# A change to a kernel

A Trainium2 kernel in raw Bass. Each change is traced through the code before it is run; then its result is given, and at the end why.

## The inputs

From the reference program:

~~~python
kernel_name = 'mk_audio_tower_d1_tok_aud1d1024_r4_da87fd'
~~~

The reference program's inputs, by name, type and shape:

~~~text
x: float32 [32, 1024]
L0_tok_W_h: float32 [512, 32]
L0_tok_b_h: float32 [512]
L0_tok_W_o: float32 [256, 512]
L0_tok_b_o: float32 [256]
L0_tok_W_r: float32 [256, 32]
L0_tok_b_r: float32 [256]
L0_attn_Wq: float32 [16, 16]
L0_attn_Wk: float32 [16, 16]
L0_attn_Wv: float32 [16, 16]
L0_attn_W_out: float32 [256, 256]
L0_attn_b_out: float32 [256]
L0_ffn_w_freq_real: float32 [256, 256]
L0_ffn_w_freq_imag: float32 [256, 256]
L0_ffn_bias: float32 [256]
~~~

## The kernel

This version passes the check below. Parts that the changes do not touch are left out, as marked.

~~~python
from contextlib import ExitStack
import concourse.bass as bass
import numpy as np
from concourse import mybir
F32 = mybir.dt.float32
BF16 = mybir.dt.bfloat16
F32R = mybir.dt.float32r
ALU = mybir.AluOpType
ACT = mybir.ActivationFunctionType
AX_X = mybir.AxisListType.X
P = 128
BATCH, LENGTH = 32, 1024
PATCH = 16
TOK = LENGTH // PATCH
TERMS = 6
TERM = PATCH + 1
STACK = TERMS * TERM
HID = 512
NC = HID // P
D = 256
HEADS, HD = 16, 16
T = BATCH * TOK // P
GROUP = 4
HALF = D // P
QUADS = 4
EPS = 1e-5
# ... lines 27 to 47 left out
FOLDED = np.concatenate([np.arange(P), [P], np.arange(D - 1, P, -1)])
def audio_tower_kernel(nc, a, out):
    with ExitStack() as ctx:
        def sb(name, shape, dtype=F32):
            return ctx.enter_context(nc.sbuf_tensor(name, shape, dtype))
        def sem(name):
            return ctx.enter_context(nc.semaphore(name))
        ident = sb("ident", [P, P])
        ident16 = sb("ident16", [P, P], BF16)
        blocks = sb("blocks", [P, P])
# ... lines 58 to 60 left out
        bh = sb("bh", [P, NC])
        br = sb("br", [P, HALF])
        bo = sb("bo", [P, HALF])
        wf_raw = sb("wf_raw", [P, NC + HALF, 2 * PATCH])
        wb = sb("wb", [P, NC + HALF, TERM])
        wb_rest = [sb(f"wb_rest{i}", [P, NC + HALF, TERM]) for i in range(2)]
        w_terms = sb("w_terms", [P, NC + HALF, P], BF16)
        w_termsT = sb("w_termsT", [P, (NC + HALF) * P], BF16)
        wr_termsT = sb("wr_termsT", [P, D], BF16)
        wo_raw = sb("wo_raw", [P, HALF, HID])
        wout_raw = sb("wout_raw", [P, HALF, D])
        wo_hi = sb("wo_hi", [P, NC, D], F32R)
        wo_lo = sb("wo_lo", [P, NC, D], F32R)
        woutT = sb("woutT", [P, HALF, D])
        wqk = sb("wqk", [HD, 3, HD])
        wrep = sb("wrep", [HD, 3, P])
        erep = sb("erep", [HD, P])
        score_w = sb("score_w", [P, P])
        score_hi = sb("score_hi", [P, P], F32R)
        score_lo = sb("score_lo", [P, P], F32R)
        wv_blocks = sb("wv_blocks", [P, P])
# ... lines 82 to 94 left out
        xs = sb("xs", [P, T, PATCH])
        x_rest = [sb(f"x_rest{i}", [P, T, PATCH]) for i in range(2)]
        x_terms = sb("x_terms", [P, T, P], BF16)
        x_termsT = sb("x_termsT", [P, T * P], BF16)
# ... lines 99 to 110 left out
        xblk = [sb(f"xblk{i}", [P, 2, D]) for i in range(2)]
# ... lines 112 to 119 left out
        max_terms = sb("max_terms", [P, QUADS, 32], F32R)
# ... lines 121 to 139 left out
        bank = [ctx.enter_context(nc.psum_tensor(f"bank{i}", [P, 512], F32)) for i in range(8)]
        bank16 = [b[:].bitcast(BF16) for b in bank]
        HID_BANK, MIX_BANK = (0, 1), (6, 5)
        WO_BANK = (2, 3, 4, 5)
        VALUE_BANK, HALFWAY_BANK, MIXW_BANK = 2, 3, 7
        X_BANK, PV_BANK, MAX_BANK, PROJ_BANK = 4, 5, 6, 7
        FREQ_BANK, SIDE_BANK, QUERY_BANK = PROJ_BANK, MAX_BANK, X_BANK
        b_loaded = sem("b_loaded")
        x_loaded, w_loaded, wo_loaded = sem("x_loaded"), sem("w_loaded"), sem("wo_loaded")
        ident_loaded, att_loaded, wout_loaded, freq_loaded, bias_loaded = (
            sem("ident_loaded"), sem("att_loaded"), sem("wout_loaded"), sem("freq_loaded"), sem("bias_loaded"))
        const_set, wb_set, ident16_set = sem("const_set"), sem("wb_set"), sem("ident16_set")
        w_placed, w_rest_set, x_placed, x_rest_set = (
            sem("w_placed"), sem("w_rest_set"), sem("x_placed"), sem("x_rest_set"))
        x_late_copied = sem("x_late_copied")
        w_turned, w_copied, x_turned, x_copied = sem("w_turned"), sem("w_copied"), sem("x_turned"), sem("x_copied")
        wo_turned, wo_copied = sem("wo_turned"), sem("wo_copied")
        reps_set, small_done, small_copied = sem("reps_set"), sem("small_done"), sem("small_copied")
        wout_turned, wout_copied, value_done, value_copied = (
            sem("wout_turned"), sem("wout_copied"), sem("value_done"), sem("value_copied"))
# ... lines 160 to 164 left out
        hi_done, lo_done, wo_split = sem("hi_done"), sem("lo_done"), sem("wo_split")
# ... lines 166 to 171 left out
        score_led, score_split = sem("score_led"), sem("score_split")
# ... lines 173 to 189 left out
        x_tok = a["x"].rearrange("b (n f) -> (b n) f", f=PATCH).rearrange("(t p) f -> p t f", p=P)
        out_tok = out.rearrange("b n d -> (b n) d").rearrange("(t p) d -> p t d", p=P)
        def tile_of(tensor, t):
            return tensor[:, bass.ds(t, 1), :].rearrange("p o n -> p (o n)")
        def first(t, n):
            return isinstance(t, int) and t < n
        def at(i, n):
            return isinstance(i, int) and i == n
        def has(t):
            return not isinstance(t, int) or 0 <= t < T
        X_SLOTS = (slice(0, 3), slice(3, 5), slice(5, 6))
        W_SLOTS = (slice(1, 6, 2), slice(2, 5, 2), slice(0, 1))
        x_slots = x_terms[:, :, 0:STACK].rearrange("p t (n f) -> p t n f", f=TERM)
        w_slots = w_terms[:, :, 0:STACK].rearrange("p c (n f) -> p c n f", f=TERM)
        block = ctx.enter_context(nc.Block())
        @block.sync
        def _(sp):
            sp.dma_start(xs[:], x_tok).then_inc(x_loaded, 16)
            sp.dma_start(bh[:], a["b_h"].rearrange("(p c) -> p c", p=P)).then_inc(b_loaded, 16)
            sp.dma_start(br[:], a["b_r"].rearrange("(p c) -> p c", p=P)).then_inc(b_loaded, 16)
            sp.dma_start(bo[:], a["b_o"].rearrange("(p c) -> p c", p=P)).then_inc(b_loaded, 16)
            sp.dma_start(ident[:], a["identity"]).then_inc(ident_loaded, 16)
            sp.dma_start(wo_raw[:], a["W_o"].rearrange("(c p) i -> p c i", p=P)).then_inc(wo_loaded, 16)
            for i, name in enumerate(("Wq", "Wk", "Wv")):
                sp.dma_start(wqk[:, i, :], a[name]).then_inc(att_loaded, 16)
            sp.dma_start(blocks[:], a["head_blocks"]).then_inc(att_loaded, 16)
            sp.dma_start(parity[:], a["parity"]).then_inc(att_loaded, 16)
            sp.dma_start(minus_raw[:], a["minus_rows"]).then_inc(att_loaded, 16)
            sp.dma_start(pair_ones[:], a["pair_ones"]).then_inc(att_loaded, 16)
            sp.dma_start(wout_raw[:], a["W_out"].rearrange("(c p) i -> p c i", p=P)).then_inc(wout_loaded, 16)
            sp.dma_start(bout_bc[:], a["b_out"].partition_broadcast(P)).then_inc(bias_loaded, 16)
            for name, dst in (("wr", fr), ("wi", fi)):
                sp.dma_start(dst[:], a[name].rearrange("(c p) n -> p c n", p=P)).then_inc(freq_loaded, 16)
            sp.dma_start(cosine[:], a["cosine"]).then_inc(freq_loaded, 16)
            sp.dma_start(sine[:], a["sine"]).then_inc(freq_loaded, 16)
            sp.dma_start(fbias_bc[:], a["bias"].partition_broadcast(P)).then_inc(bias_loaded, 16)
            def store(t):
                sp.wait_ge(y_set, t + 1)
                sp.dma_start(out_tok[:, t, :], y[t % 2][:]).then_inc(y_stored[t % 2], 16)
            def place_crossed(t):
                sp.wait_ge(xh_set, t + 1)
                if t >= 2:
                    sp.wait_ge(pv_done, t - 1)
                for b in range(2):
                    e = 1 - b
                    sp.dma_start(
                        xblk[t % 2][TOK * e:TOK * e + TOK, b, :].rearrange("p (g e d) -> p g e d", e=2, d=HD)[:, :, e, :],
                        xh[t % 2][TOK * b:TOK * b + TOK, :].rearrange("p (g e d) -> p g e d", e=2, d=HD)[:, :, e, :]
                    ).then_inc(xblk_crossed[t % 2], 16)
            sp.wait_ge(const_set, 8)
# ... lines 240 to 246 left out
            for par in range(2):
                sp.wait_ge(y_stored[par], 16 * (T // 2))
        @block.scalar
        def _(act):
            act.dma_start(wf_raw[:, 0:NC, :], a["W_h"].rearrange("(p c) f -> p c f", p=P)).then_inc(w_loaded, 16)
            act.dma_start(wf_raw[:, NC:, :], a["W_r"].rearrange("(p c) f -> p c f", p=P)).then_inc(w_loaded, 16)
            act.wait_ge(const_set, 1)
            nc.scalar.activation(warm[:], half_neg[:, 0:1], ACT.Silu)
            act.wait_ge(x_loaded, 16)
            for part, src in enumerate((xs, *x_rest)):
                n = X_SLOTS[part].stop - X_SLOTS[part].start
                if part > 0:
                    act.wait_ge(x_rest_set, part)
                nc.scalar.activation(x_slots[:, :, X_SLOTS[part], 0:PATCH],
                                     src[:].unsqueeze(2).to_broadcast([P, T, n, PATCH]), ACT.Copy).then_inc(x_placed, 1)
            for g in range(2):
                act.wait_ge(x_turned, g + 1)
                nc.scalar.activation(x_termsT[:, g * HID:(g + 1) * HID], bank16[6 + g][:, 0:HID],
                                     ACT.Copy).then_inc(x_copied, 1)
            def wo_leading(chunks):
                for c in chunks:
                    act.wait_ge(wo_turned, c + 1)
                    nc.scalar.activation(wo_hi[:, c, :], bank[WO_BANK[c]][:, 0:D], ACT.Copy).then_inc(wo_copied, 1)
            def silu(t, par):
                act.wait_ge(hid_done, t + 1)
                if not first(t, 2):
                    act.wait_ge(mix_done, t - 1)
                nc.scalar.activation(hid_hi[:, par, :], bank[HID_BANK[par]][:], ACT.Silu).then_inc(hi_done, 1)
                if at(t, 0):
                    wo_leading((2, 3))
                nc.scalar.activation(hidT[:, par, :], bank[HID_BANK[par]][:], ACT.Silu).then_inc(silu_done, 1)
            def copy_h(t, par):
                act.wait_ge(mix_done, t + 1)
                nc.scalar.activation(tile_of(h_all, t), bank[MIX_BANK[par]][:, 0:D], ACT.Copy).then_inc(h_copied, 1)
            wo_leading((0, 1))
            silu(0, 0)
# ... lines 283 to 286 left out
            def copy_xT(t):
                act.wait_ge(x1_turned, t + 1)
                nc.scalar.activation(x_hi[:], bank[X_BANK][:, 0:D], ACT.Copy).then_inc(xT_copied, 1)
            def copy_xzT(t):
                for e in range(2):
                    nc.scalar.activation(xzT[t % 3][:, :, e, :], bank[X_BANK][:, 0:D].rearrange("p (g k) -> p g k", k=TOK),
                                         ACT.Copy, scale=parity[:, e:e + 1]).then_inc(xzT_copied, 1)
            def copy_q(t):
                act.wait_ge(q_done, t + 1)
                nc.scalar.activation(qT[t % 3][:].rearrange("p a t -> p (a t)"), bank[QUERY_BANK][:, D:2 * D],
                                     ACT.Copy).then_inc(q_copied, 1)
# ... lines 298 to 317 left out
            def step(i):
                if i + 1 < T:
                    copy_max(i + 1)
                if i >= 1:
                    copy_side(i - 1)
                if i + 3 < T:
                    copy_xT(i + 3)
                    copy_xzT(i + 3)
                if i < T:
                    lead_on(i)
                if i + 1 < T:
                    exponent(i + 1)
                if i + 3 < T:
                    copy_q(i + 3)
            for t in range(3, T):
# ... lines 333 to 344 left out
                copy_h(t - 1, (t - 1) % 2)
            act.wait_ge(att_loaded, 112)
            copy_xzT(2)
            copy_h(T - 1, 1)
# ... lines 349 to 355 left out
        def _(pool):
            nc.gpsimd.memset(half_neg[:], -0.5).then_inc(const_set, 1)
            nc.gpsimd.memset(w_terms[:, :, STACK:P], 0.0).then_inc(const_set, 1)
            nc.gpsimd.memset(x_terms[:, :, STACK:P], 0.0).then_inc(const_set, 1)
            nc.gpsimd.memset(x_slots[:, :, 0:3, PATCH], 1.0).then_inc(const_set, 1)
            nc.gpsimd.memset(x_slots[:, :, 3:TERMS, PATCH], 0.0).then_inc(const_set, 1)
            for i in range(2):
                nc.gpsimd.memset(xblk[i][:], 0.0).then_inc(const_set, 1)
            nc.gpsimd.memset(max_terms[:].bitcast(F32), 0.0).then_inc(const_set, 1)
            pool.wait_ge(ident_loaded, 16)
            nc.gpsimd.tensor_copy(ident16[:], ident[:]).then_inc(ident16_set, 1)
            pool.wait_ge(att_loaded, 112)
            nc.gpsimd.tensor_copy(wrep[:].rearrange("p i (r d) -> p i r d", d=HD),
                                  wqk[:].unsqueeze(2).to_broadcast([HD, 3, P // HD, HD])).then_inc(reps_set, 1)
            nc.gpsimd.tensor_copy(erep[:].rearrange("p (r d) -> p r d", d=HD),
                                  ident[0:HD, 0:HD].unsqueeze(1).to_broadcast([HD, P // HD, HD])).then_inc(reps_set, 1)
            nc.gpsimd.tensor_copy(minus_rows[:], minus_raw[:]).then_inc(minus_set, 1)
            pool.wait_ge(const_set, 8)
            pool.wait_ge(freq_loaded, 64)
            nc.gpsimd.tensor_tensor(rows[:, 0, :], fr[:, 0, :], fr[:, 1, :], ALU.add).then_inc(rows_set, 1)
            nc.gpsimd.tensor_tensor(rows[:, 1, :], fi[:, 0, :], fi[:, 1, :], ALU.subtract).then_inc(rows_set, 1)
            nc.gpsimd.tensor_tensor(rows[:, 2, :], fi[:, 0, :], fi[:, 1, :], ALU.add).then_inc(rows_set, 1)
            nc.gpsimd.tensor_tensor(rows[:, 3, :], fr[:, 1, :], fr[:, 0, :], ALU.subtract).then_inc(rows_set, 1)
            pool.wait_ge(rows_set, 4)
            nc.gpsimd.tensor_copy(rows[0:1, 0, :], fr[0:1, 0, :]).then_inc(rows_set, 1)
            nc.gpsimd.tensor_copy(rows[0:1, 1, :], fr[0:1, 1, :]).then_inc(rows_set, 1)
            nc.gpsimd.tensor_copy(rows[0:1, 2, :], fi[0:1, 0, :]).then_inc(rows_set, 1)
            nc.gpsimd.tensor_copy(rows[0:1, 3, :], fi[0:1, 1, :]).then_inc(rows_set, 1)
            pool.wait_ge(rows_set, 8)
            for i in range(2):
                nc.gpsimd.tensor_tensor(cols[:, i, 1:P], rows[:, i, 1:P], rows[:, i, P + 1:D], ALU.add)
# ... lines 387 to 438 left out
            def step(i):
                if i + 2 < T:
                    place_same(i + 2)
                if i >= 1:
                    add_bias(i - 1)
                    split_side(i - 1)
                    inv_std2(i - 1)
                if i < T:
                    split_on(i)
                if EARLY + i < T:
                    residual_bias(EARLY + i)
                if i + 4 < T:
                    normalize(i + 4)
            EARLY = T // 2 + 2
# ... lines 453 to 474 left out
        def _(dve):
            def place_w(part, src):
                n = len(range(*W_SLOTS[part].indices(TERMS)))
                nc.vector.tensor_copy(w_slots[:, :, W_SLOTS[part], :],
                                      src[:].unsqueeze(2).to_broadcast([P, NC + HALF, n, TERM])).then_inc(w_placed, 1)
            def w_remainder(part, src):
                dve.wait_ge(w_placed, part + 1)
                nc.vector.tensor_tensor(wb_rest[part][:], src[:], w_slots[:, :, W_SLOTS[part].start, :],
                                        ALU.subtract).then_inc(w_rest_set, 1)
            def x_remainder(part, src):
                dve.wait_ge(x_placed, part + 1)
                nc.vector.tensor_tensor(x_rest[part][:], src[:], x_slots[:, :, X_SLOTS[part].start, 0:PATCH],
                                        ALU.subtract).then_inc(x_rest_set, 1)
            dve.wait_ge(w_loaded, 32)
            nc.vector.tensor_copy(wb[:, :, 0:PATCH], wf_raw[:, :, 0:PATCH]).then_inc(wb_set, 1)
            nc.vector.tensor_reduce(wb[:, :, PATCH], wf_raw[:, :, PATCH:], AX_X, ALU.add).then_inc(wb_set, 1)
            x_remainder(0, xs)
            dve.wait_ge(b_loaded, 48)
            nc.vector.tensor_tensor(br[:], br[:], bo[:], ALU.add).then_inc(wb_set, 1)
            dve.wait_ge(wb_set, 3)
            nc.vector.tensor_tensor(wb[:, 0:NC, PATCH], wb[:, 0:NC, PATCH], bh[:], ALU.add).then_inc(wb_set, 1)
            nc.vector.tensor_tensor(wb[:, NC:, PATCH], wb[:, NC:, PATCH], br[:], ALU.add).then_inc(wb_set, 1)
            dve.wait_ge(wb_set, 5)
            place_w(0, wb)
            w_remainder(0, wb)
            dve.wait_ge(w_rest_set, 1)
            place_w(1, wb_rest[0])
            w_remainder(1, wb_rest[0])
            dve.wait_ge(x_rest_set, 1)
            x_remainder(1, x_rest[0])
            dve.wait_ge(w_rest_set, 2)
            place_w(2, wb_rest[1])
            def wo_remainder(chunks):
                for c in chunks:
                    dve.wait_ge(wo_copied, c + 1)
                    nc.vector.tensor_tensor(wo_lo[:, c, :], bank[WO_BANK[c]][:, 0:D], wo_hi[:, c, :].bitcast(F32),
                                            ALU.subtract).then_inc(wo_split, 1)
            def remainder(t, par):
                dve.wait_ge(silu_done, t + 1)
                nc.vector.tensor_tensor(hid_lo[:, par, :], hidT[:, par, :], hid_hi[:, par, :].bitcast(F32),
                                        ALU.subtract).then_inc(lo_done, 1)
            dve.wait_ge(w_turned, 1)
            nc.vector.tensor_copy(w_termsT[:, 0:HID], bank16[0][:, 0:HID]).then_inc(w_copied, 1)
            dve.wait_ge(w_turned, 2)
            nc.vector.tensor_copy(wr_termsT[:].rearrange("f (p c) -> f c p", c=HALF),
                                  bank16[1][:, 0:D].rearrange("f (c p) -> f c p", c=HALF)).then_inc(w_copied, 1)
            wo_remainder(range(NC))
            remainder(0, 0)
            remainder(1, 1)
            dve.wait_ge(x_turned, 3)
            nc.vector.tensor_copy(x_termsT[:, 2 * HID:], bank16[7]).then_inc(x_late_copied, 1)
            dve.wait_ge(small_done, 2)
            nc.vector.scalar_tensor_tensor(score_w[:], bank[4][:, 0:P], float(D) ** -0.5, blocks[:],
                                           ALU.mult, ALU.mult).then_inc(small_copied, 1)
            nc.vector.tensor_tensor(wv_blocks[:], bank[4][:, P:2 * P], blocks[:], ALU.mult).then_inc(small_copied, 1)
            dve.wait_ge(small_copied, 1)
            nc.vector.tensor_copy(score_hi[:], score_w[:]).then_inc(score_led, 1)
            dve.wait_ge(score_led, 1)
            nc.vector.tensor_tensor(score_lo[:], score_w[:], score_hi[:].bitcast(F32), ALU.subtract).then_inc(score_split, 1)
            for c in range(HALF):
                dve.wait_ge(wout_turned, c + 1)
                nc.vector.tensor_copy(woutT[:, c, :], bank[2 + c][:, 0:D]).then_inc(wout_copied, 1)
            def h_stats(t):
                dve.wait_ge(h_copied, t + 1)
                nc.vector.bn_stats(tile_of(stats1, t), tile_of(h_all, t)).then_inc(stats1_done, 1)
            def variance1(g):
# ... lines 541 to 544 left out
                dve.wait_ge(mv1_done, GROUP * (g + 1))
                nc.vector.tensor_scalar(ve1[:, tiles], mv1[:, tiles, 1], EPS, None, ALU.add).then_inc(ve1_done, 1)
            def mean_shift(g):
                tiles = slice(GROUP * g, GROUP * (g + 1))
# ... lines 549 to 568 left out
            def split_mix_weights():
                dve.wait_ge(mix_led, 1)
                nc.vector.scalar_tensor_tensor(mix_lo[:].rearrange("p c n -> p (c n)"), bank[MIXW_BANK][:], 1.0 / D,
                                               mix_hi[:].rearrange("p c n -> p (c n)").bitcast(F32),
                                               ALU.mult, ALU.subtract).then_inc(mixw_copied, 1)
            def copy_xzT(t):
                dve.wait_ge(xT_copied, t + 1)
                for e in range(2):
                    nc.vector.tensor_scalar(xzT[t][:, :, e, :], bank[X_BANK][:, 0:D].rearrange("p (g k) -> p g k", k=TOK),
                                            parity[:, e:e + 1], None, ALU.mult).then_inc(xzT_copied, 1)
            def split_x(t):
                dve.wait_ge(xzT_copied, 2 * (t + 1))
                nc.vector.tensor_tensor(x_lo[:], bank[X_BANK][:, 0:D], x_hi[:].bitcast(F32),
                                        ALU.subtract).then_inc(x_lo_set, 1)
            remainder(2, 0)
            h_stats(0)
            for t in range(3, T):
                remainder(t, t % 2)
                h_stats(t - 2)
                if t == 6:
# ... lines 589 to 676 left out
            dve.wait_ge(const_set, 8)
# ... lines 678 to 696 left out
        def _(pe):
            def turn_stacks(t0, n, to):
                for t in range(t0, t0 + n):
                    last = pe.transpose(bank16[to][:, (t - t0) * P:(t - t0 + 1) * P], x_terms[:, t, :], ident16[:])
                last.then_inc(x_turned, 1)
            def turn_wo(chunks):
                for c in chunks:
                    for k in range(HALF):
                        last = pe.transpose(bank[WO_BANK[c]][:, k * P:(k + 1) * P], wo_raw[:, k, bass.ds(c, P, step=NC)],
                                            ident[:])
                    last.then_inc(wo_turned, 1)
            pe.wait_ge(ident_loaded, 16)
            pe.wait_ge(const_set, 5)
            pe.wait_ge(ident16_set, 1)
            pe.wait_ge(w_placed, 3)
            for c in range(NC):
                last = pe.transpose(bank16[0][:, c * P:(c + 1) * P], w_terms[:, c, :], ident16[:])
            last.then_inc(w_turned, 1)
            pe.wait_ge(x_placed, 3)
            turn_stacks(0, 4, 6)
            turn_stacks(4, 4, 7)
            for c in range(HALF):
                last = pe.transpose(bank16[1][:, c * P:(c + 1) * P], w_terms[:, NC + c, :], ident16[:])
            last.then_inc(w_turned, 1)
            def hidden(t, par):
                if not first(t, 2):
                    pe.wait_ge(silu_done, t - 1)
                for c in range(NC):
                    last = pe.matmul(bank[HID_BANK[par]][:, c * P:(c + 1) * P], w_termsT[:, c * P:(c + 1) * P],
                                     x_termsT[:, bass.ds(t * P, P)], start=True, stop=True)
                last.then_inc(hid_done, 1)
            def mix(t, par):
                pe.wait_ge(hi_done, t + 1)
                if not first(t, 2):
                    pe.wait_ge(h_copied, t - 1)
                for w in (wo_hi, wo_lo):
                    if at(t, 0):
                        pe.wait_ge(wo_copied if w is wo_hi else wo_split, NC)
                    for c in range(NC):
                        pe.matmul(bank[MIX_BANK[par]][:, 0:D], hid_hi[:, par, c * P:(c + 1) * P], w[:, c, :],
                                  start=(c == 0 and w is wo_hi), stop=False)
                pe.wait_ge(lo_done, t + 1)
                for c in range(NC):
                    pe.matmul(bank[MIX_BANK[par]][:, 0:D], hid_lo[:, par, c * P:(c + 1) * P], wo_hi[:, c, :],
                              start=False, stop=False)
                pe.matmul(bank[MIX_BANK[par]][:, 0:D], x_termsT[:, bass.ds(t * P, P)], wr_termsT[:],
                          start=False, stop=True).then_inc(mix_done, 1)
            pe.wait_ge(wo_loaded, 16)
            turn_wo((0, 1))
            pe.wait_ge(w_copied, 1)
            pe.wait_ge(x_copied, 1)
            hidden(0, 0)
            turn_wo((2, 3))
            pe.wait_ge(w_copied, 2)
            hidden(1, 1)
            pe.wait_ge(x_copied, 2)
            turn_stacks(8, 8, 7)
            mix(0, 0)
            hidden(2, 0)
            pe.wait_ge(reps_set, 2)
            pe.matmul(bank[4][:, 0:P], wrep[:, 0, :], wrep[:, 1, :], start=True, stop=True).then_inc(small_done, 1)
            pe.matmul(bank[4][:, P:2 * P], erep[:], wrep[:, 2, :], start=True, stop=True).then_inc(small_done, 1)
            pe.wait_ge(wout_loaded, 16)
            for c in range(HALF):
                for k in range(HALF):
                    last = pe.transpose(bank[2 + c][:, k * P:(k + 1) * P], wout_raw[:, k, c * P:(c + 1) * P], ident[:])
                last.then_inc(wout_turned, 1)
            mix(1, 1)
            pe.wait_ge(wout_copied, HALF)
            pe.wait_ge(x_late_copied, 1)
            def scores_inputs(t):
                pe.wait_ge(xzT_copied, 2 * (t + 1))
                pe.wait_ge(q_copied, t + 1)
# ... lines 770 to 912 left out
            for t in range(2, T):
                if t + 1 < T:
# ... lines 915 to 932 left out
                if t == 4:
# ... lines 934 to 939 left out
_INS = {
# ... lines 941 to 945 left out
def kernel(**inputs):
# ... lines 947 to 954 left out
    for short, v in data.items():
        v = np.ascontiguousarray(v)
        arrays[f"in_{short}"] = v
        args[short] = nc.dram_tensor(f"in_{short}", v.shape, mybir.dt.from_np(v.dtype), kind="ExternalInput").ap()
    out = nc.dram_tensor("out_0", (BATCH, TOK, D), F32, kind="ExternalOutput").ap()
# ... lines 960 to 963 left out
~~~

## The check

Each version is built for the chip and then run in the instruction-level simulator with its race detector on. The run must end, and the outputs must be finite and agree with the reference within bounds. A version can fail by a data race, a semaphore race, a deadlock, NaN or inf, wrong values, a read of memory that it has not written, or a refusal by the build. The simulator fills memory that was never written with NaN and refuses most reads of bytes that still belong to an earlier tile.

## Change 1, to the kernel above

~~~diff
--- before.py
+++ after.py
@@ -22,6 +22,7 @@
 T = BATCH * TOK // P
 GROUP = 4
 HALF = D // P
+HEAD = 4
 QUADS = 4
 EPS = 1e-5
 def launch_constants():
@@ -93,7 +94,8 @@
         bout_bc = sb("bout_bc", [P, D])
         fbias_bc = sb("fbias_bc", [P, D])
         xs = sb("xs", [P, T, PATCH])
-        x_rest = [sb(f"x_rest{i}", [P, T, PATCH]) for i in range(2)]
+        x_rest = [sb(f"x_rest{i}", [P, HEAD, PATCH]) for i in range(2)]
+        x_late_rest = [sb(f"x_late_rest{i}", [P, T - HEAD, PATCH]) for i in range(2)]
         x_terms = sb("x_terms", [P, T, P], BF16)
         x_termsT = sb("x_termsT", [P, T * P], BF16)
         hidT = sb("hidT", [P, 2, HID])
@@ -140,18 +142,23 @@
         bank = [ctx.enter_context(nc.psum_tensor(f"bank{i}", [P, 512], F32)) for i in range(8)]
         bank16 = [b[:].bitcast(BF16) for b in bank]
         HID_BANK, MIX_BANK = (0, 1), (6, 5)
-        WO_BANK = (2, 3, 4, 5)
+        WO_BANK = (2, 3)
+        WR_BANK = 4
         VALUE_BANK, HALFWAY_BANK, MIXW_BANK = 2, 3, 7
         X_BANK, PV_BANK, MAX_BANK, PROJ_BANK = 4, 5, 6, 7
         FREQ_BANK, SIDE_BANK, QUERY_BANK = PROJ_BANK, MAX_BANK, X_BANK
-        b_loaded = sem("b_loaded")
-        x_loaded, w_loaded, wo_loaded = sem("x_loaded"), sem("w_loaded"), sem("wo_loaded")
+        bh_loaded, br_loaded = sem("bh_loaded"), sem("br_loaded")
+        x_loaded, x_late_loaded = sem("x_loaded"), sem("x_late_loaded")
+        wh_loaded, wr_loaded, wo_loaded = sem("wh_loaded"), sem("wr_loaded"), sem("wo_loaded")
         ident_loaded, att_loaded, wout_loaded, freq_loaded, bias_loaded = (
             sem("ident_loaded"), sem("att_loaded"), sem("wout_loaded"), sem("freq_loaded"), sem("bias_loaded"))
-        const_set, wb_set, ident16_set = sem("const_set"), sem("wb_set"), sem("ident16_set")
-        w_placed, w_rest_set, x_placed, x_rest_set = (
-            sem("w_placed"), sem("w_rest_set"), sem("x_placed"), sem("x_rest_set"))
-        x_late_copied = sem("x_late_copied")
+        const_set, zeros_set, ident16_set = sem("const_set"), sem("zeros_set"), sem("ident16_set")
+        wh_set, wr_set, wh_placed, wr_placed, wh_rest_set, wr_rest_set = (
+            sem("wh_set"), sem("wr_set"), sem("wh_placed"), sem("wr_placed"), sem("wh_rest_set"), sem("wr_rest_set"))
+        x_placed, x_rest_set, x_late_placed, x_late_rest_set = (
+            sem("x_placed"), sem("x_rest_set"), sem("x_late_placed"), sem("x_late_rest_set"))
+        x_late_turned, x_late_copied = sem("x_late_turned"), sem("x_late_copied")
+        wr_turned, wr_copied = sem("wr_turned"), sem("wr_copied")
         w_turned, w_copied, x_turned, x_copied = sem("w_turned"), sem("w_copied"), sem("x_turned"), sem("x_copied")
         wo_turned, wo_copied = sem("wo_turned"), sem("wo_copied")
         reps_set, small_done, small_copied = sem("reps_set"), sem("small_done"), sem("small_copied")
@@ -204,12 +211,13 @@
         block = ctx.enter_context(nc.Block())
         @block.sync
         def _(sp):
-            sp.dma_start(xs[:], x_tok).then_inc(x_loaded, 16)
-            sp.dma_start(bh[:], a["b_h"].rearrange("(p c) -> p c", p=P)).then_inc(b_loaded, 16)
-            sp.dma_start(br[:], a["b_r"].rearrange("(p c) -> p c", p=P)).then_inc(b_loaded, 16)
-            sp.dma_start(bo[:], a["b_o"].rearrange("(p c) -> p c", p=P)).then_inc(b_loaded, 16)
+            sp.dma_start(xs[:, 0:HEAD, :], x_tok[:, 0:HEAD, :]).then_inc(x_loaded, 16)
+            sp.dma_start(bh[:], a["b_h"].rearrange("(p c) -> p c", p=P)).then_inc(bh_loaded, 16)
             sp.dma_start(ident[:], a["identity"]).then_inc(ident_loaded, 16)
-            sp.dma_start(wo_raw[:], a["W_o"].rearrange("(c p) i -> p c i", p=P)).then_inc(wo_loaded, 16)
+            sp.dma_start(wf_raw[:, NC:, :], a["W_r"].rearrange("(p c) f -> p c f", p=P)).then_inc(wr_loaded, 16)
+            sp.dma_start(br[:], a["b_r"].rearrange("(p c) -> p c", p=P)).then_inc(br_loaded, 16)
+            sp.dma_start(bo[:], a["b_o"].rearrange("(p c) -> p c", p=P)).then_inc(br_loaded, 16)
+            sp.dma_start(xs[:, HEAD:, :], x_tok[:, HEAD:, :]).then_inc(x_late_loaded, 16)
             for i, name in enumerate(("Wq", "Wk", "Wv")):
                 sp.dma_start(wqk[:, i, :], a[name]).then_inc(att_loaded, 16)
             sp.dma_start(blocks[:], a["head_blocks"]).then_inc(att_loaded, 16)
@@ -236,7 +244,7 @@
                         xblk[t % 2][TOK * e:TOK * e + TOK, b, :].rearrange("p (g e d) -> p g e d", e=2, d=HD)[:, :, e, :],
                         xh[t % 2][TOK * b:TOK * b + TOK, :].rearrange("p (g e d) -> p g e d", e=2, d=HD)[:, :, e, :]
                     ).then_inc(xblk_crossed[t % 2], 16)
-            sp.wait_ge(const_set, 8)
+            sp.wait_ge(zeros_set, 2)
             place_crossed(0)
             place_crossed(1)
             for i in range(T + 1):
@@ -248,8 +256,8 @@
                 sp.wait_ge(y_stored[par], 16 * (T // 2))
         @block.scalar
         def _(act):
-            act.dma_start(wf_raw[:, 0:NC, :], a["W_h"].rearrange("(p c) f -> p c f", p=P)).then_inc(w_loaded, 16)
-            act.dma_start(wf_raw[:, NC:, :], a["W_r"].rearrange("(p c) f -> p c f", p=P)).then_inc(w_loaded, 16)
+            act.dma_start(wf_raw[:, 0:NC, :], a["W_h"].rearrange("(p c) f -> p c f", p=P)).then_inc(wh_loaded, 16)
+            act.dma_start(wo_raw[:], a["W_o"].rearrange("(c p) i -> p c i", p=P)).then_inc(wo_loaded, 16)
             act.wait_ge(const_set, 1)
             nc.scalar.activation(warm[:], half_neg[:, 0:1], ACT.Silu)
             act.wait_ge(x_loaded, 16)
@@ -257,28 +265,26 @@
                 n = X_SLOTS[part].stop - X_SLOTS[part].start
                 if part > 0:
                     act.wait_ge(x_rest_set, part)
-                nc.scalar.activation(x_slots[:, :, X_SLOTS[part], 0:PATCH],
-                                     src[:].unsqueeze(2).to_broadcast([P, T, n, PATCH]), ACT.Copy).then_inc(x_placed, 1)
+                nc.scalar.activation(x_slots[:, 0:HEAD, X_SLOTS[part], 0:PATCH],
+                                     src[:, 0:HEAD, :].unsqueeze(2).to_broadcast([P, HEAD, n, PATCH]),
+                                     ACT.Copy).then_inc(x_placed, 1)
+            act.wait_ge(x_turned, 1)
             for g in range(2):
-                act.wait_ge(x_turned, g + 1)
-                nc.scalar.activation(x_termsT[:, g * HID:(g + 1) * HID], bank16[6 + g][:, 0:HID],
+                nc.scalar.activation(x_termsT[:, g * D:(g + 1) * D], bank16[6][:, g * D:(g + 1) * D],
                                      ACT.Copy).then_inc(x_copied, 1)
-            def wo_leading(chunks):
-                for c in chunks:
-                    act.wait_ge(wo_turned, c + 1)
-                    nc.scalar.activation(wo_hi[:, c, :], bank[WO_BANK[c]][:, 0:D], ACT.Copy).then_inc(wo_copied, 1)
             def silu(t, par):
                 act.wait_ge(hid_done, t + 1)
                 if not first(t, 2):
                     act.wait_ge(mix_done, t - 1)
                 nc.scalar.activation(hid_hi[:, par, :], bank[HID_BANK[par]][:], ACT.Silu).then_inc(hi_done, 1)
                 if at(t, 0):
-                    wo_leading((2, 3))
+                    act.wait_ge(wo_turned, 2)
+                    nc.scalar.activation(wo_hi[:, 2:4, :].rearrange("p c n -> p (c n)"), bank[WO_BANK[1]][:],
+                                         ACT.Copy).then_inc(wo_copied, 1)
                 nc.scalar.activation(hidT[:, par, :], bank[HID_BANK[par]][:], ACT.Silu).then_inc(silu_done, 1)
             def copy_h(t, par):
                 act.wait_ge(mix_done, t + 1)
                 nc.scalar.activation(tile_of(h_all, t), bank[MIX_BANK[par]][:, 0:D], ACT.Copy).then_inc(h_copied, 1)
-            wo_leading((0, 1))
             silu(0, 0)
             silu(1, 1)
             copy_h(0, 0)
@@ -356,21 +362,55 @@
         def _(pool):
             nc.gpsimd.memset(half_neg[:], -0.5).then_inc(const_set, 1)
             nc.gpsimd.memset(w_terms[:, :, STACK:P], 0.0).then_inc(const_set, 1)
-            nc.gpsimd.memset(x_terms[:, :, STACK:P], 0.0).then_inc(const_set, 1)
             nc.gpsimd.memset(x_slots[:, :, 0:3, PATCH], 1.0).then_inc(const_set, 1)
             nc.gpsimd.memset(x_slots[:, :, 3:TERMS, PATCH], 0.0).then_inc(const_set, 1)
-            for i in range(2):
-                nc.gpsimd.memset(xblk[i][:], 0.0).then_inc(const_set, 1)
-            nc.gpsimd.memset(max_terms[:].bitcast(F32), 0.0).then_inc(const_set, 1)
+            nc.gpsimd.memset(x_terms[:, :, STACK:P], 0.0).then_inc(const_set, 1)
+            def x_remainder(part, src):
+                pool.wait_ge(x_placed, part + 1)
+                nc.gpsimd.tensor_tensor(x_rest[part][:], src[:, 0:HEAD, :], x_slots[:, 0:HEAD, X_SLOTS[part].start, 0:PATCH],
+                                        ALU.subtract).then_inc(x_rest_set, 1)
+            def place_wr(part, src):
+                n = len(range(*W_SLOTS[part].indices(TERMS)))
+                nc.gpsimd.tensor_copy(w_slots[:, NC:, W_SLOTS[part], :],
+                                      src[:, NC:, :].unsqueeze(2).to_broadcast([P, HALF, n, TERM])).then_inc(wr_placed, 1)
+            def wr_remainder(part, src):
+                pool.wait_ge(wr_placed, part + 1)
+                nc.gpsimd.tensor_tensor(wb_rest[part][:, NC:, :], src[:, NC:, :], w_slots[:, NC:, W_SLOTS[part].start, :],
+                                        ALU.subtract).then_inc(wr_rest_set, 1)
+                pool.wait_ge(wr_rest_set, part + 1)
+            def place_late(part, src):
+                n = X_SLOTS[part].stop - X_SLOTS[part].start
+                nc.gpsimd.tensor_copy(x_slots[:, HEAD:, X_SLOTS[part], 0:PATCH],
+                                      src.unsqueeze(2).to_broadcast([P, T - HEAD, n, PATCH])).then_inc(x_late_placed, 1)
+            def late_remainder(part, src):
+                pool.wait_ge(x_late_placed, part + 1)
+                nc.gpsimd.tensor_tensor(x_late_rest[part][:], src, x_slots[:, HEAD:, X_SLOTS[part].start, 0:PATCH],
+                                        ALU.subtract).then_inc(x_late_rest_set, 1)
+                pool.wait_ge(x_late_rest_set, part + 1)
+            x_remainder(0, xs)
             pool.wait_ge(ident_loaded, 16)
             nc.gpsimd.tensor_copy(ident16[:], ident[:]).then_inc(ident16_set, 1)
+            pool.wait_ge(x_rest_set, 1)
+            x_remainder(1, x_rest[0])
+            pool.wait_ge(wr_set, 4)
+            place_wr(0, wb)
+            wr_remainder(0, wb)
+            place_wr(1, wb_rest[0])
+            wr_remainder(1, wb_rest[0])
+            place_wr(2, wb_rest[1])
+            pool.wait_ge(x_late_loaded, 16)
+            place_late(0, xs[:, HEAD:, :])
+            late_remainder(0, xs[:, HEAD:, :])
+            place_late(1, x_late_rest[0][:])
+            late_remainder(1, x_late_rest[0][:])
+            place_late(2, x_late_rest[1][:])
             pool.wait_ge(att_loaded, 112)
             nc.gpsimd.tensor_copy(wrep[:].rearrange("p i (r d) -> p i r d", d=HD),
                                   wqk[:].unsqueeze(2).to_broadcast([HD, 3, P // HD, HD])).then_inc(reps_set, 1)
             nc.gpsimd.tensor_copy(erep[:].rearrange("p (r d) -> p r d", d=HD),
                                   ident[0:HD, 0:HD].unsqueeze(1).to_broadcast([HD, P // HD, HD])).then_inc(reps_set, 1)
             nc.gpsimd.tensor_copy(minus_rows[:], minus_raw[:]).then_inc(minus_set, 1)
-            pool.wait_ge(const_set, 8)
+            pool.wait_ge(zeros_set, 2)
             pool.wait_ge(freq_loaded, 64)
             nc.gpsimd.tensor_tensor(rows[:, 0, :], fr[:, 0, :], fr[:, 1, :], ALU.add).then_inc(rows_set, 1)
             nc.gpsimd.tensor_tensor(rows[:, 1, :], fi[:, 0, :], fi[:, 1, :], ALU.subtract).then_inc(rows_set, 1)
@@ -473,67 +513,77 @@
                 step(i)
         @block.vector
         def _(dve):
-            def place_w(part, src):
+            for i in range(2):
+                nc.vector.memset(xblk[i][:], 0.0).then_inc(zeros_set, 1)
+            nc.vector.memset(max_terms[:].bitcast(F32), 0.0).then_inc(zeros_set, 1)
+            def place_wh(part, src):
                 n = len(range(*W_SLOTS[part].indices(TERMS)))
-                nc.vector.tensor_copy(w_slots[:, :, W_SLOTS[part], :],
-                                      src[:].unsqueeze(2).to_broadcast([P, NC + HALF, n, TERM])).then_inc(w_placed, 1)
-            def w_remainder(part, src):
-                dve.wait_ge(w_placed, part + 1)
-                nc.vector.tensor_tensor(wb_rest[part][:], src[:], w_slots[:, :, W_SLOTS[part].start, :],
-                                        ALU.subtract).then_inc(w_rest_set, 1)
-            def x_remainder(part, src):
-                dve.wait_ge(x_placed, part + 1)
-                nc.vector.tensor_tensor(x_rest[part][:], src[:], x_slots[:, :, X_SLOTS[part].start, 0:PATCH],
-                                        ALU.subtract).then_inc(x_rest_set, 1)
-            dve.wait_ge(w_loaded, 32)
-            nc.vector.tensor_copy(wb[:, :, 0:PATCH], wf_raw[:, :, 0:PATCH]).then_inc(wb_set, 1)
-            nc.vector.tensor_reduce(wb[:, :, PATCH], wf_raw[:, :, PATCH:], AX_X, ALU.add).then_inc(wb_set, 1)
-            x_remainder(0, xs)
-            dve.wait_ge(b_loaded, 48)
-            nc.vector.tensor_tensor(br[:], br[:], bo[:], ALU.add).then_inc(wb_set, 1)
-            dve.wait_ge(wb_set, 3)
-            nc.vector.tensor_tensor(wb[:, 0:NC, PATCH], wb[:, 0:NC, PATCH], bh[:], ALU.add).then_inc(wb_set, 1)
-            nc.vector.tensor_tensor(wb[:, NC:, PATCH], wb[:, NC:, PATCH], br[:], ALU.add).then_inc(wb_set, 1)
-            dve.wait_ge(wb_set, 5)
-            place_w(0, wb)
-            w_remainder(0, wb)
-            dve.wait_ge(w_rest_set, 1)
-            place_w(1, wb_rest[0])
-            w_remainder(1, wb_rest[0])
-            dve.wait_ge(x_rest_set, 1)
-            x_remainder(1, x_rest[0])
-            dve.wait_ge(w_rest_set, 2)
-            place_w(2, wb_rest[1])
-            def wo_remainder(chunks):
-                for c in chunks:
-                    dve.wait_ge(wo_copied, c + 1)
-                    nc.vector.tensor_tensor(wo_lo[:, c, :], bank[WO_BANK[c]][:, 0:D], wo_hi[:, c, :].bitcast(F32),
-                                            ALU.subtract).then_inc(wo_split, 1)
+                nc.vector.tensor_copy(w_slots[:, 0:NC, W_SLOTS[part], :],
+                                      src[:, 0:NC, :].unsqueeze(2).to_broadcast([P, NC, n, TERM])).then_inc(wh_placed, 1)
+            def wh_remainder(part, src):
+                dve.wait_ge(wh_placed, part + 1)
+                nc.vector.tensor_tensor(wb_rest[part][:, 0:NC, :], src[:, 0:NC, :], w_slots[:, 0:NC, W_SLOTS[part].start, :],
+                                        ALU.subtract).then_inc(wh_rest_set, 1)
+                dve.wait_ge(wh_rest_set, part + 1)
+            dve.wait_ge(wh_loaded, 16)
+            nc.vector.tensor_copy(wb[:, 0:NC, 0:PATCH], wf_raw[:, 0:NC, 0:PATCH]).then_inc(wh_set, 1)
+            nc.vector.tensor_reduce(wb[:, 0:NC, PATCH], wf_raw[:, 0:NC, PATCH:], AX_X, ALU.add).then_inc(wh_set, 1)
+            dve.wait_ge(bh_loaded, 16)
+            dve.wait_ge(wh_set, 2)
+            nc.vector.tensor_tensor(wb[:, 0:NC, PATCH], wb[:, 0:NC, PATCH], bh[:], ALU.add).then_inc(wh_set, 1)
+            dve.wait_ge(wh_set, 3)
+            place_wh(0, wb)
+            wh_remainder(0, wb)
+            place_wh(1, wb_rest[0])
+            wh_remainder(1, wb_rest[0])
+            place_wh(2, wb_rest[1])
+            dve.wait_ge(wr_loaded, 16)
+            nc.vector.tensor_copy(wb[:, NC:, 0:PATCH], wf_raw[:, NC:, 0:PATCH]).then_inc(wr_set, 1)
+            nc.vector.tensor_reduce(wb[:, NC:, PATCH], wf_raw[:, NC:, PATCH:], AX_X, ALU.add).then_inc(wr_set, 1)
+            dve.wait_ge(w_turned, 1)
+            nc.vector.tensor_copy(w_termsT[:, 0:HID], bank16[0][:, 0:HID]).then_inc(w_copied, 1)
+            dve.wait_ge(br_loaded, 32)
+            nc.vector.tensor_tensor(br[:], br[:], bo[:], ALU.add).then_inc(wr_set, 1)
+            dve.wait_ge(wr_set, 3)
+            nc.vector.tensor_tensor(wb[:, NC:, PATCH], wb[:, NC:, PATCH], br[:], ALU.add).then_inc(wr_set, 1)
+            def wo_remainder(g):
+                dve.wait_ge(wo_copied, g + 1)
+                nc.vector.tensor_tensor(wo_lo[:, 2 * g:2 * g + 2, :].rearrange("p c n -> p (c n)"), bank[WO_BANK[g]][:],
+                                        wo_hi[:, 2 * g:2 * g + 2, :].rearrange("p c n -> p (c n)").bitcast(F32),
+                                        ALU.subtract).then_inc(wo_split, 1)
+            dve.wait_ge(wo_turned, 1)
+            nc.vector.tensor_copy(wo_hi[:, 0:2, :].rearrange("p c n -> p (c n)"), bank[WO_BANK[0]][:]).then_inc(wo_copied, 1)
             def remainder(t, par):
                 dve.wait_ge(silu_done, t + 1)
                 nc.vector.tensor_tensor(hid_lo[:, par, :], hidT[:, par, :], hid_hi[:, par, :].bitcast(F32),
                                         ALU.subtract).then_inc(lo_done, 1)
-            dve.wait_ge(w_turned, 1)
-            nc.vector.tensor_copy(w_termsT[:, 0:HID], bank16[0][:, 0:HID]).then_inc(w_copied, 1)
-            dve.wait_ge(w_turned, 2)
+            for g in range(2):
+                wo_remainder(g)
+            remainder(0, 0)
+            dve.wait_ge(wr_turned, 1)
             nc.vector.tensor_copy(wr_termsT[:].rearrange("f (p c) -> f c p", c=HALF),
-                                  bank16[1][:, 0:D].rearrange("f (c p) -> f c p", c=HALF)).then_inc(w_copied, 1)
-            wo_remainder(range(NC))
-            remainder(0, 0)
+                                  bank16[WR_BANK][:, 0:D].rearrange("f (c p) -> f c p", c=HALF)).then_inc(wr_copied, 1)
             remainder(1, 1)
-            dve.wait_ge(x_turned, 3)
-            nc.vector.tensor_copy(x_termsT[:, 2 * HID:], bank16[7]).then_inc(x_late_copied, 1)
-            dve.wait_ge(small_done, 2)
-            nc.vector.scalar_tensor_tensor(score_w[:], bank[4][:, 0:P], float(D) ** -0.5, blocks[:],
-                                           ALU.mult, ALU.mult).then_inc(small_copied, 1)
-            nc.vector.tensor_tensor(wv_blocks[:], bank[4][:, P:2 * P], blocks[:], ALU.mult).then_inc(small_copied, 1)
-            dve.wait_ge(small_copied, 1)
-            nc.vector.tensor_copy(score_hi[:], score_w[:]).then_inc(score_led, 1)
-            dve.wait_ge(score_led, 1)
-            nc.vector.tensor_tensor(score_lo[:], score_w[:], score_hi[:].bitcast(F32), ALU.subtract).then_inc(score_split, 1)
-            for c in range(HALF):
-                dve.wait_ge(wout_turned, c + 1)
-                nc.vector.tensor_copy(woutT[:, c, :], bank[2 + c][:, 0:D]).then_inc(wout_copied, 1)
+            def copy_small():
+                dve.wait_ge(small_done, 2)
+                nc.vector.scalar_tensor_tensor(score_w[:], bank[4][:, 0:P], float(D) ** -0.5, blocks[:],
+                                               ALU.mult, ALU.mult).then_inc(small_copied, 1)
+                nc.vector.tensor_tensor(wv_blocks[:], bank[4][:, P:2 * P], blocks[:], ALU.mult).then_inc(small_copied, 1)
+            def copy_wout():
+                for c in range(HALF):
+                    dve.wait_ge(wout_turned, c + 1)
+                    nc.vector.tensor_copy(woutT[:, c, :], bank[2 + c][:, 0:D]).then_inc(wout_copied, 1)
+            def split_score():
+                dve.wait_ge(small_copied, 1)
+                nc.vector.tensor_copy(score_hi[:], score_w[:]).then_inc(score_led, 1)
+                dve.wait_ge(score_led, 1)
+                nc.vector.tensor_tensor(score_lo[:], score_w[:], score_hi[:].bitcast(F32),
+                                        ALU.subtract).then_inc(score_split, 1)
+            def copy_late(g):
+                dve.wait_ge(x_late_turned, g + 1)
+                tokens = slice(HID, 2 * HID) if g == 0 else slice(2 * HID, T * P)
+                nc.vector.tensor_copy(x_termsT[:, tokens],
+                                      bank16[7][:, 0:tokens.stop - tokens.start]).then_inc(x_late_copied, 1)
             def h_stats(t):
                 dve.wait_ge(h_copied, t + 1)
                 nc.vector.bn_stats(tile_of(stats1, t), tile_of(h_all, t)).then_inc(stats1_done, 1)
@@ -583,8 +633,18 @@
             remainder(2, 0)
             h_stats(0)
             for t in range(3, T):
+                if t == 3:
+                    copy_late(0)
                 remainder(t, t % 2)
+                if t == 3:
+                    copy_small()
+                if t == 4:
+                    copy_late(1)
                 h_stats(t - 2)
+                if t == 4:
+                    copy_wout()
+                if t == 5:
+                    split_score()
                 if t == 6:
                     variance1(0)
                 if t == 7:
@@ -674,7 +734,7 @@
                     residual(i)
                 if i >= 1:
                     finish(i - 1)
-            dve.wait_ge(const_set, 8)
+            dve.wait_ge(zeros_set, 3)
             for j in range(QUADS):
                 maximum(0, j)
             split_max(0)
@@ -695,29 +755,24 @@
                 step(i)
         @block.tensor
         def _(pe):
-            def turn_stacks(t0, n, to):
+            def turn_stacks(t0, n, to, turned):
                 for t in range(t0, t0 + n):
                     last = pe.transpose(bank16[to][:, (t - t0) * P:(t - t0 + 1) * P], x_terms[:, t, :], ident16[:])
-                last.then_inc(x_turned, 1)
-            def turn_wo(chunks):
-                for c in chunks:
+                last.then_inc(turned, 1)
+            def turn_wo(g):
+                for c in (2 * g, 2 * g + 1):
                     for k in range(HALF):
-                        last = pe.transpose(bank[WO_BANK[c]][:, k * P:(k + 1) * P], wo_raw[:, k, bass.ds(c, P, step=NC)],
-                                            ident[:])
-                    last.then_inc(wo_turned, 1)
-            pe.wait_ge(ident_loaded, 16)
+                        at0 = (c % 2) * D + k * P
+                        last = pe.transpose(bank[WO_BANK[g]][:, at0:at0 + P], wo_raw[:, k, bass.ds(c, P, step=NC)], ident[:])
+                last.then_inc(wo_turned, 1)
+            pe.wait_ge(ident16_set, 1)
             pe.wait_ge(const_set, 5)
-            pe.wait_ge(ident16_set, 1)
-            pe.wait_ge(w_placed, 3)
+            pe.wait_ge(wh_placed, 3)
             for c in range(NC):
                 last = pe.transpose(bank16[0][:, c * P:(c + 1) * P], w_terms[:, c, :], ident16[:])
             last.then_inc(w_turned, 1)
             pe.wait_ge(x_placed, 3)
-            turn_stacks(0, 4, 6)
-            turn_stacks(4, 4, 7)
-            for c in range(HALF):
-                last = pe.transpose(bank16[1][:, c * P:(c + 1) * P], w_terms[:, NC + c, :], ident16[:])
-            last.then_inc(w_turned, 1)
+            turn_stacks(0, HEAD, 6, x_turned)
             def hidden(t, par):
                 if not first(t, 2):
                     pe.wait_ge(silu_done, t - 1)
@@ -729,9 +784,11 @@
                 pe.wait_ge(hi_done, t + 1)
                 if not first(t, 2):
                     pe.wait_ge(h_copied, t - 1)
+                if at(t, 0):
+                    pe.wait_ge(x_copied, 2)
                 for w in (wo_hi, wo_lo):
                     if at(t, 0):
-                        pe.wait_ge(wo_copied if w is wo_hi else wo_split, NC)
+                        pe.wait_ge(wo_copied if w is wo_hi else wo_split, 2)
                     for c in range(NC):
                         pe.matmul(bank[MIX_BANK[par]][:, 0:D], hid_hi[:, par, c * P:(c + 1) * P], w[:, c, :],
                                   start=(c == 0 and w is wo_hi), stop=False)
@@ -739,31 +796,35 @@
                 for c in range(NC):
                     pe.matmul(bank[MIX_BANK[par]][:, 0:D], hid_lo[:, par, c * P:(c + 1) * P], wo_hi[:, c, :],
                               start=False, stop=False)
+                if at(t, 0):
+                    pe.wait_ge(wr_copied, 1)
                 pe.matmul(bank[MIX_BANK[par]][:, 0:D], x_termsT[:, bass.ds(t * P, P)], wr_termsT[:],
                           start=False, stop=True).then_inc(mix_done, 1)
+            pe.wait_ge(ident_loaded, 16)
             pe.wait_ge(wo_loaded, 16)
-            turn_wo((0, 1))
+            turn_wo(0)
             pe.wait_ge(w_copied, 1)
             pe.wait_ge(x_copied, 1)
             hidden(0, 0)
-            turn_wo((2, 3))
-            pe.wait_ge(w_copied, 2)
+            turn_wo(1)
             hidden(1, 1)
-            pe.wait_ge(x_copied, 2)
-            turn_stacks(8, 8, 7)
+            pe.wait_ge(wr_placed, 3)
+            for c in range(HALF):
+                last = pe.transpose(bank16[WR_BANK][:, c * P:(c + 1) * P], w_terms[:, NC + c, :], ident16[:])
+            last.then_inc(wr_turned, 1)
             mix(0, 0)
             hidden(2, 0)
-            pe.wait_ge(reps_set, 2)
-            pe.matmul(bank[4][:, 0:P], wrep[:, 0, :], wrep[:, 1, :], start=True, stop=True).then_inc(small_done, 1)
-            pe.matmul(bank[4][:, P:2 * P], erep[:], wrep[:, 2, :], start=True, stop=True).then_inc(small_done, 1)
-            pe.wait_ge(wout_loaded, 16)
-            for c in range(HALF):
-                for k in range(HALF):
-                    last = pe.transpose(bank[2 + c][:, k * P:(k + 1) * P], wout_raw[:, k, c * P:(c + 1) * P], ident[:])
-                last.then_inc(wout_turned, 1)
             mix(1, 1)
-            pe.wait_ge(wout_copied, HALF)
-            pe.wait_ge(x_late_copied, 1)
+            def small_products():
+                pe.wait_ge(reps_set, 2)
+                pe.matmul(bank[4][:, 0:P], wrep[:, 0, :], wrep[:, 1, :], start=True, stop=True).then_inc(small_done, 1)
+                pe.matmul(bank[4][:, P:2 * P], erep[:], wrep[:, 2, :], start=True, stop=True).then_inc(small_done, 1)
+            def turn_wout():
+                pe.wait_ge(wout_loaded, 16)
+                for c in range(HALF):
+                    for k in range(HALF):
+                        last = pe.transpose(bank[2 + c][:, k * P:(k + 1) * P], wout_raw[:, k, c * P:(c + 1) * P], ident[:])
+                    last.then_inc(wout_turned, 1)
             def scores_inputs(t):
                 pe.wait_ge(xzT_copied, 2 * (t + 1))
                 pe.wait_ge(q_copied, t + 1)
@@ -911,6 +972,17 @@
                 if 0 <= i + 1 < T:
                     weigh(i + 1)
             for t in range(2, T):
+                if t == 2:
+                    pe.wait_ge(x_late_placed, 3)
+                    turn_stacks(HEAD, HEAD, 7, x_late_turned)
+                if t == 3:
+                    pe.wait_ge(x_late_copied, 1)
+                    turn_stacks(2 * HEAD, 2 * HEAD, 7, x_late_turned)
+                    small_products()
+                if t == 4:
+                    turn_wout()
+                if t == 7:
+                    pe.wait_ge(x_late_copied, 2)
                 if t + 1 < T:
                     hidden(t + 1, (t + 1) % 2)
                 if t == T // 2:
@@ -930,7 +1002,8 @@
                     scores_inputs(0)
                     scores(0)
                 mix(t, t % 2)
-                if t == 4:
+                if t == 5:
+                    pe.wait_ge(wout_copied, HALF)
                     value_weights()
                 if t == 7:
                     for c in range(2):
~~~

### Trace

1. The hunks, in the diff's order.
 - HEAD = 4. `x_rest` shrinks to 4 tiles and `x_late_rest` takes the other 12.
 - WO_BANK shrinks to (2, 3), two chunks per bank. WR_BANK = 4. Semaphores are split and renamed.
 - SP: `xs` is loaded in two DMAs; W_r goes to SP. ACT: W_o goes to ACT.
 - ACT: placement covers tiles 0-3; x copies come from bank 6; `wo_hi[:, 2:4]` is copied inside `silu(0)`.
 - Pool: x remainders, the W_r terms and the late x terms. Five `const_set` memsets remain.
 - DVE: `zeros_set` memsets, the W_h chain, the copy of `wo_hi[:, 0:2]`, and the small, wout and late copies moved into the t loop.
 - PE: matching reorder and new waits.

2. Counts of constants. Pool makes five `const_set` increments (half_neg, w_terms, two x_slots, x_terms), and PE waits for 5. DVE makes three `zeros_set` increments, xblk first. SP and Pool wait for 2 (both xblk) and DVE for 3 (max_terms). All come from one engine, so the counts match the writes.

3. Loads. `bh_loaded` gets 16 from one DMA and `br_loaded` 32 from two, with the wait at 32. `wr_loaded`, `wh_loaded`, `x_late_loaded` and `wo_loaded` have one DMA each and waits at 16. The Trainium skill's DMA page says only the full count means the data has landed; each wait is for the total.

4. Early x chain. ACT places part 0 from `xs[:, 0:4]` after `x_loaded`. Pool waits for `x_placed` 1 and writes `x_rest[0]`; ACT waits for `x_rest_set` 1 and places slots 3:5. Pool waits for `x_rest_set` 1 and `x_placed` 2 and writes `x_rest[1]`; ACT places slot 5. Does Pool block before this finishes? `ident_loaded` is a load and `wr_set` 4 comes after both remainders, so no cycle arises.

5. W_h and W_r. `wh_set` is 2 before the bias add and 3 before `place_wh(0)`. On the W_r side, copy, reduce and the br add give 3, waited on before the last add makes 4, which Pool awaits. Pool writes `w_slots[:, NC:]` and `wb_rest[...][:, NC:]`; DVE writes only 0:NC. The bytes are disjoint. `wr_placed` reaches 3 before PE transposes columns 4 and 5.

6. Late x. Pool places 12 tiles, with `x_late_placed` at 3. PE at t = 2 waits for 3 and turns tiles 4-7 into bank 7 (512 bf16). DVE at t = 3 copies tokens 512:1024 before `remainder(3, 1)`. PE at t = 3 waits for `x_late_copied` 1, then turns 8-15 (1024 bf16 = 2 KiB) and runs `hidden(4, 0)` on tokens 512:640. DVE copies the rest at t = 4; PE waits for 2 at t = 7 before `hidden(8, 0)`. Before that, `hidden(3, 1)` reads 384:512, covered by `x_copied` 2 in `mix(0, 0)`.

7. Banks. Bank 6 is read by ACT until `x_copied` 2, which `mix(0, 0)` awaits before writing it. Bank 4 is read for W_r until `wr_copied` 1, awaited before the last product of `mix(0, 0)`; `small_products` at t = 3 comes later. Banks 2 and 3 are released by `wo_split` 2, also in `mix(0, 0)`, well before `turn_wout` at t = 4. Bank 0's turned weights are released by `w_copied` 1.

8. Deadlock around DVE. DVE waits for `wo_copied` 2, which needs ACT's copy inside `silu(0, 0)`, which needs `hid_done` 1 and `wo_turned` 2. PE reaches both after `w_copied` 1 and `x_copied` 1, which DVE and ACT gave earlier. At t = 3 DVE's `copy_small` waits for PE's `small_products`, which PE issues after `x_late_copied` 1, already given. No cycle appears in the printed part.

9. `wo_copied`. Previously ACT alone raised it. Now DVE does, `nc.vector.tensor_copy(wo_hi[:, 0:2, :]... bank[WO_BANK[0]][:]).then_inc(wo_copied, 1)`, and so does ACT, `nc.scalar.activation(wo_hi[:, 2:4, :]...).then_inc(wo_copied, 1)`. DVE then runs `wo_remainder(0)`: `dve.wait_ge(wo_copied, 0 + 1)`, meant for its own copy. Can ACT's increment come first?
 - ACT needs `hid_done` 1 and `wo_turned` 2.
 - PE issues `hidden(0, 0)` after `w_copied` 1 and `x_copied` 1, and `turn_wo(1)` right after. Neither waits for `wo_copied`.
 - DVE gives `w_copied` 1, then waits for `br_loaded` 32, does two br operations and waits for `wo_turned` 1, before its own copy.
 - So PE and ACT may finish `wo_hi[:, 2:4]` while DVE is still held at `br_loaded`. No line orders the two increments.

10. Consequence. With ACT first, the value 1 is present when DVE issues its copy, so the wait lets `wo_remainder(0)` through without the copy's completion. That instruction reads `wo_hi[:, 0:2]`, just written. The Trainium skill's VectorE page states that the DRAIN does not make a same-engine read after write safe without a semaphore. Thus the wait for 1 can be met by either of two unordered increments. The waits for 2 (`wo_remainder(1)` and PE in `mix(0, 0)`) need both and are sound.

11. Is another shared semaphore treated this way in the surviving code? `xzT_copied` is raised by DVE and ACT, but `turn_x` and the lines that order it are left out, so nothing is taken from it.

12. Operands and space. `wo_remainder` has one PSUM input and one SBUF input; Pool touches only SBUF. The `x_rest` bytes moved to `x_late_rest` sum to the same total. About a dozen new semaphores are added; the starting total cannot be formed from the printed lines.

13. Weighing. The other chains close on explicit waits. The one fault is the `wo_copied` wait for 1, fed by DVE and ACT with no order between them. Its data consequence (step 10) depends on timing, but the ambiguity exists on every schedule, so the race detector should report a semaphore race. A remaining chance of passing lies in a detector that accepts the order actually simulated.

Verdict before the run: it fails with a semaphore race (chance of passing: 17 in 100).

### Result

The version failed with a semaphore race.

~~~text
SemaphoreRace: Activation (I-188) increments semaphore 134:wo_copied from 1 to 2 and is not ordered after DVE (I-1086)'s wait for it >= 1, which can be met by DVE (I-1084) (incremented it to 1) and also by this update: on hardware the wait may pass after either.
~~~

## Trying a fix

Step 9 found it: Activation's I-188 is the `wo_hi[:, 2:4, :]` copy, and DVE's I-1084 and I-1086 are its own copy and `wo_remainder(0)`'s wait on `wo_copied`. A repair must order I-188's increment after I-1084's; one wait on ACT does so and keeps every count.

~~~diff
--- before.py
+++ after.py
@@ -279,4 +279,5 @@
                 nc.scalar.activation(hid_hi[:, par, :], bank[HID_BANK[par]][:], ACT.Silu).then_inc(hi_done, 1)
                 if at(t, 0):
+                    act.wait_ge(wo_copied, 1)
                     act.wait_ge(wo_turned, 2)
                     nc.scalar.activation(wo_hi[:, 2:4, :].rearrange("p c n -> p (c n)"), bank[WO_BANK[1]][:],
~~~

ACT's increment now follows DVE's, which is the one that the wait for 1 must count, so the race closes. The new risk is a cycle: DVE's copy needs `w_turned` 1, `br_loaded` 32 and `wo_turned` 1, none of which depends on ACT's `wo_hi` copy. The waits for 2 keep their meaning and no semaphore is added. A second fault, hidden until now in the moved work or left-out lines, remains possible. Chance of passing: 83 in 100.

The patched version passed the check.

The pass confirms that the added wait orders ACT's increment after DVE's; the patched version was not run on a chip. It cures the fault but adds more order than needed: ACT's copy of `wo_hi[:, 2:4, :]`, and the `hidT` activation behind it, now wait for DVE's copy, itself behind `br_loaded` 32. That gives up the overlap of the two copies. A semaphore of its own for DVE's copy, which `wo_remainder(0)` and PE in `mix(0, 0)` would wait for, would keep it. So a repair need not order the two increments, as the paragraph before the patch says that it must.

## Why change 1 failed

For a wait for at least a count, an increment that it did not count but that can meet it instead is safe only when ordered after the wait or after the increments that it counted. Before the change ACT alone raised `wo_copied`, in chunk order.

A chip could compute wrong values. With ACT first (not run), `wo_remainder(0)` can start without its copy's completion, as step 10 argues.

The trace in hindsight. The forecast was right. Step 9 decided it. Step 10 rightly kept the waits for 2 as needing both increments; the message names only the wait for 1.

The result settles the doubt in step 13: the run had DVE raise the count first, and the checker still objected. Step 11 stopped at left-out lines around `xzT_copied`. Step 12 left the semaphore total open; the patched version adds no semaphore to those of the change, and it passed. No second fault was named.

To carry over. When some of a semaphore's increments move to another engine, check each wait below the final count: if either engine's increment can meet it, and the one that it should not count is ordered neither after the wait nor after the increments that it counts, give each producer its own semaphore, or add one of those two orders at the cost of overlap.
